# A change to a kernel

A Trainium2 kernel in raw Bass. Each change is traced through the code before it is run; then its result is given, and at the end why.

## The inputs

From the reference program:

~~~python
kernel_name = 'mk_gnn_resnorm_d1_gnn_r8_15c3ff'
~~~

The reference program's inputs, by name, type and shape:

~~~text
x: float32 [1250, 768]
src: int32 [41250]
dst: int32 [41250]
edge_weight1: float32 [41250, 1]
L0_gnn_W_ah: float32 [768, 768]
L0_gnn_b_ah: float32 [768]
L0_gnn_W0: float32 [768, 768]
L0_gnn_a_src0: float32 [4, 192]
L0_gnn_a_dst0: float32 [4, 192]
L0_gnn_b0: float32 [768]
L0_gnn_W1: float32 [768, 768]
L0_gnn_a_src1: float32 [4, 192]
L0_gnn_a_dst1: float32 [4, 192]
L0_gnn_b1: float32 [768]
L0_gnn_W2: float32 [768, 768]
L0_gnn_a_src2: float32 [4, 192]
L0_gnn_a_dst2: float32 [4, 192]
L0_gnn_b2: float32 [768]
L0_gnn_W_out: float32 [2304, 768]
L0_gnn_b_out: float32 [768]
~~~

## The kernel

This version passes the check below. Parts that the changes do not touch are left out, as marked.

~~~python
from contextlib import ExitStack
import concourse.bass as bass
from concourse import mybir
N, D = 1250, 768
LAYERS, HEADS = 3, 4
C = D // HEADS
EDGES = 41250
SLOPE = 0.2
EPS = 1e-05
PT = 125
NT = N // PT
KP = 128
KT = D // KP
LH = LAYERS * HEADS
WD = 12
NW = -(-N // WD)
NP = NW * WD
MC = NT * WD
UNITS = [(w, min(w + 2, NW)) for w in range(0, NW, 2)]
NU = len(UNITS)
BANKS = [(w, min(w + 4, NW)) for w in range(0, NW, 4)]
NG = len(BANKS)
CPW = 4
EPR = 2
SLOT = KP * CPW
# ... lines 26 to 28 left out
GE = 33
GP = EDGES // (PT * GE)
PASSES = -(-EDGES // MORE)
BLOCKS = CPW // EPR * 2
BATCHES = [(0, 4, 4), (4, 8, 12), (12, 20, 24), (24, 32, 40), (40, 52, 60), (60, 76, 84), (84, 96, NW)]
WIDEST = max(z - a for a, m, z in BATCHES)
ONES = 3
RING = 250
# ... lines 37 to 48 stand in the diff
HW = C + 1
PAIRS = LH // 2
DEFER = LH - 3
# ... lines 52 to 66 stand in the diff
HEAD_START = 3
SPLIT = range(8, 15)
FEAT = 6
# ... lines 70 to 72 left out
PK = 2 * C // KP
WO_ORDER = list(range(HI_FIRST)) + list(SPLIT) + [k for k in range(HI_FIRST, LAYERS * KT) if k not in SPLIT]
OK = LAYERS * KT
PSLOTS = 5
XSLOTS = 2
VSLOTS = 3
NOBODY = -3.0e38
ROWS16 = (slice(0, 112), slice(112, PT))
HUGE = 1.0e30
# ... lines 82 to 90 stand in the diff
    return min(2 * bank_of(b) + 3, NU - 1)
def in_block(d):
    return min(d // PT, NT - 1)
def batch_of(w):
    return [i for i, (a, z) in enumerate(BATCHES) if a <= w < z][0]
def gnn_program(nc, x, xT_rows, dst, edges, W_ah, b_ah, W_all, a_all, b_all, W_out, b_out, out):
# ... lines 97 to 100 left out
    h_dram = nc.dram_tensor("h_dram", (N, LH, C), f32).ap()
    as_dram = nc.dram_tensor("as_dram", (LH, N), f32).ap()
    u_dram = nc.dram_tensor("u_dram", (2 * LH, N), f32).ap()
    xs_dram = nc.dram_tensor("xs_dram", (NT, KP, OK, PT), f32).ap()
    with ExitStack() as ctx:
        def sb(name, shape, dt=f32):
# ... lines 107 to 113 left out
        R_CNT = region("R_CNT", 6304)
        R_W = region("R_W", 11440)
        R_X1 = region("R_X1", 7504)
        R_XIN = region("R_XIN", 7616)
        R_MASK = region("R_MASK", 6256)
        R_HOUT = region("R_HOUT", 2 * D)
        R_ROWS = region("R_ROWS", OK * D - 6256 - 2 * D)
        R_EXP = region("R_EXP", 5000)
        assert at["R_W"] == at["R_CNT"] + 4 * 6304
        assert at["R_ROWS"] == at["R_MASK"] + 4 * (6256 + 2 * D)
        def rounded(name, region, start, shape):
            return nc.alloc_sbuf_tensor_at(name, [128, *shape], f32r, offset=at[region] + 4 * start)
        def view(region, start, rows, shape, dt=f32):
            size = 1
            for s in shape:
                size *= s
            words = size * (2 if dt in (f16, bf16, u16) else 4) // 4
            v = region[0:rows, start:start + words]
            if dt != f32:
                v = v.bitcast(dt)
            names = "abcd"[:len(shape)]
            if len(shape) > 1:
                v = v.rearrange(f"p ({' '.join(names)}) -> p {' '.join(names)}",
                                **dict(zip(names[1:], shape[1:])))
            return v, start + words
        cntT, _ = view(R_CNT, 0, PT, (NT, NP), u16)
        mask, _ = view(R_MASK, 0, PT, (NT, N), bf16)
# ... lines 141 to 153 left out
        reach_g, o = view(R_CNT, o, PT, (2, NW, 2), f16)
        reach, o = view(R_CNT, o, PT, (2, NW))
# ... lines 156 to 176 stand in the diff
        keys, o = view(R_EXP, o, KP, (NW, BLOCKS * EPR), f16)
        cols, o = view(R_EXP, o, KP, (PT * EPR,), f16)
        win_at, o = view(R_EXP, o, KP, (NW,))
        Wa, o = view(R_EXP, o, KP, (2, C), bf16)
        key_e, o = view(R_EXP, o, KP, (2 * CPW * WIDEST,))
        key_room = (key_e, key_j, key_t)
        e8_more, o = view(R_EXP, o, KP, (1, MORE_CPW, 2), i32)
        keys_more, o = view(R_EXP, o, KP, (1, 2 * MORE_CPW), f16)
# ... lines 185 to 193 stand in the diff
        w_raw = [view(R_W, w_at[n][1], KP, (KT, w_wide[n]))[0][:, :, 0:HALF] for n in range(PARTS)]
        asB, o = view(R_ROWS, 0, KP, (2, N))
        masked, o = view(R_ROWS, o, PT, (2, N), bf16)
        z, o = view(R_ROWS, o, PT, (2, NT, LH))
# ... lines 198 to 204 stand in the diff
        expo, _ = view(R_EXP, o, PT, (XSLOTS, N))
        uB1, o = view(R_X1, 0, KP, (2, N))
        uB = [uB0, uB1]
        masked2, o = view(R_X1, o, PT, (LATE_ROOM, N), bf16)
        uT2, o = view(R_X1, o, 2 * LH, (N,))
        z2, o = view(R_X1, o, PT, (2, NT, LH))
        att, o = view(R_XIN, 0, PT, (NT, 2 * C))
        xsT, _ = view(R_XIN, o, KP, (PK, N))
        Wo_sb = nc.alloc_sbuf_tensor_at("Wo_sb", [128, OK, D], f32, offset=at["R_MASK"])[:]
        Wo_hi = rounded("Wo_hi", "R_CNT", 0, (OK, D))
        Wo_lo = rounded("Wo_lo", "R_MASK", 0, (OK, D))
        xs_first, _ = view(R_EXP, 0, KP, (OK, PT))
        xs_raw = [view(R_W, 7576, KP, (OK, PT))[0], view(R_X1, 0, KP, (OK, PT))[0]]
        xs_hi = [rounded("xs_hi0", "R_XIN", 0, (OK, PT)), rounded("xs_hi1", "R_X1", 2504, (OK, PT))]
        xs_lo = [rounded("xs_lo0", "R_XIN", 2256, (OK, PT)), rounded("xs_lo1", "R_X1", 4760, (OK, PT))]
        early = OK - PK
        xf_hi = rounded("xf_hi", "R_EXP", 2504, (len(SPLIT), PT))
        xf_lo = rounded("xf_lo", "R_EXP", SPLIT[0] * PT, (len(SPLIT), PT))
        xf_raw = xs_first[:, SPLIT[0]:SPLIT[-1] + 1]
        xres, _ = view(R_W, 9832, PT, (2, D))
        yt, o = view(R_EXP, 2504, PT, (2, D))
        boB, _ = view(R_EXP, o, PT, (D,))
        yo, _ = view(R_XIN, 4512, PT, (2, D))
        h_outs, _ = view(R_HOUT, 0, 128, (2, D))
        h_out = h_outs[0:PT]
        ident = sb("ident", [128, 128])
        ident16 = sb("ident16", [128, 128], f16)
# ... lines 232 to 238 stand in the diff
        def score_columns(n, w):
            return w[n][:, :, HALF:w_wide[n]].rearrange("p k (w h) -> p k w h", w=2)
        s08 = sb("s08", [PT, NT, LH])
        s02 = sb("s02", [PT, NT, LH])
        amax = sb("amax", [PT, NT, LH])
# ... lines 244 to 256 left out
        ps = ctx.enter_context(nc.psum_tensor("ps", [128, 8 * BANK], f32))
        bank = lambda b: ps[:, b * BANK:(b + 1) * BANK]
        def out_at(q, t):
            return t * 256 + (3 * BANK if q == 1 and t >= 4 else 0)
        OWN_FIRST = list(range(4, NT)) + list(range(4))
# ... lines 262 to 268 stand in the diff
            first_in late_hi late_lo bo_in wo_hi wo_used wo_lo xf_hi xf_lo xs_hi xs_lo res_used y_ps y_sum stat_done std_done yo_ready chain pchain amax_done""".split()
        S = {n: sem(n) for n in names}
        x0_in = [sem(f"x0_in{i}") for i in range(G0_PARTS)]
        x_in = [sem(f"x_in{g}") for g in range(len(GROUPS))]
        wah_in = [sem(f"wah_in{m}") for m in range(KT)]
# ... lines 274 to 281 left out
        a_in = [sem(f"a_in{l}") for l in range(LAYERS)]
        wv_in = [sem(f"wv_in{i}") for i in range(VSLOTS)]
# ... lines 284 to 291 left out
        def w_half(n):
            return W_all[n // 2].rearrange("(k p) f -> p k f", p=KP)[:, :, n % 2 * HALF:(n % 2 + 1) * HALF]
# ... lines 294 to 296 left out
        def load_slots(eng, kind, w0, w1, signal):
            for a in range(w0, w1, 4):
                z = min(a + 4, w1)
                _, places = nc.values_load_multi_w_load_instructions(
                    table[0:1, a:z], engines=[kind], min_val=0, max_val=EDGES,
                    skip_runtime_bounds_check_because="the table holds EDGES less GE times a count of groups, 0 to EDGES / GE")
                for w, place in zip(range(a, z), places):
                    eng.dma_start(e8[:, w:w + 1].rearrange("p o i s -> p (o i s)"),
                                  edges[ds(place, SLOT)].rearrange("(p i) s -> p (i s)", i=CPW)).then_inc(signal, 16)
        @block.sync
        def _(sp):
            sp.dma_start(e_int, dst.rearrange("o (p e) -> p (o e)", p=PT)).then_inc(S["edges_in"], 16)
# ... lines 309 to 317 stand in the diff
                if i >= VSLOTS:
                    sp.wait_ge(S["v_made"], 2 * HEADS * (i - VSLOTS + 1))
                sp.dma_start(Wv[:, i % VSLOTS], W_all[l, k * KP:(k + 1) * KP]).then_inc(wv_in[i % VSLOTS], 16)
            sp.wait_ge(x0_in[G0_PARTS - 2], 16)
            load_a(0)
            for k in range(V_HEAD):
                load_v(0, k)
# ... lines 325 to 340 stand in the diff
                    sp.wait_ge(S["more_read"], t * NW + w + 1)
                    start = sp.value_load(table[0:1, ds(w, 1)], min_val=0, max_val=EDGES)
                    sp.dma_start(e8_more[:, 0].rearrange("p i s -> p (i s)"),
                                 edges[ds(start + t * MORE + SLOT, MORE)].rearrange("(p i) s -> p (i s)", i=MORE_CPW)
# ... lines 345 to 351 stand in the diff
                    sp.wait_ge(S["max_made"], NT * (hh - 1))
# ... lines 353 to 367 stand in the diff
            sp.wait_ge(S["u_stored"], 16)
            uu = u_dram.rearrange("(w h) n -> h w n", w=2)
            def load_u(p, q):
                sp.dma_start(uB[q], uu[ds(2 * p + q, 1)].broadcast_to((KP, 2, N))).then_inc(uB_in[q], 16)
            def load_h(p, q):
                for rows in ROWS16:
                    sp.dma_start(hB[rows, q, :, 0:C].rearrange("n t (o c) -> n t o c", o=1),
# ... lines 375 to 384 left out
            sp.wait_ge(S["h_ps"], NT * PARTS)
            load_u(0, 1)
            sp.wait_ge(h_stored[0], 32 * (LAYERS * NT // 2 + 1))
            sp.wait_ge(h_stored[1], 32 * (LAYERS * NT // 2 + 1))
# ... lines 389 to 398 left out
            def store_u(nth, h0, h1):
                sp.wait_ge(S["uT_sb"], (nth + 1) * len(GROUPS))
# ... lines 401 to 409 left out
            sp.wait_ge(S["u_used"], LH - 1)
            sp.dma_start(xs_first[:, 0:early], xs_dram[0, :, 0:early]).then_inc(S["first_in"], 16)
            sp.wait_ge(S["u_used"], LH)
# ... lines 413 to 426 left out
            sp.wait_ge(S["p_used"], PSLOTS + LH * NT)
            for t in range(2):
                load_res(t)
            sp.dma_start(boB, b_out.broadcast_to((PT, D))).then_inc(S["bo_in"], 16)
# ... lines 431 to 442 left out
        def _(pool):
# ... lines 444 to 473 left out
            pool.wait_ge(S["h_ps"], NT * (PARTS - 1))
            nc.gpsimd.memset(hB[:, :, :, C:HW], 1.0).then_inc(S["hB_ones"], 1)
# ... lines 476 to 485 left out
            pool.wait_ge(S["max_made"], LH * NT)
# ... lines 487 to 491 left out
        def _(act):
            def load_w_ah(m):
                act.dma_start(W_ah_sb[m].rearrange("p k f -> p (k f)"), W_ah[m]).then_inc(wah_in[m], 16)
            def load_x(g):
                t0, w = GROUPS[g]
                act.dma_start(xT[g].rearrange("p k n -> p (k n)"),
                              xT_rows[:, KT * PT * t0:KT * PT * (t0 + w)]).then_inc(x_in[g], 16)
            load_w_ah(0)
            for i in range(G0_PARTS):
                kk = slice(KT // G0_PARTS * i, KT // G0_PARTS * (i + 1))
                wide = GROUPS[0][1] * PT
                act.dma_start(xT[0][:, kk].rearrange("p k n -> p (k n)"),
                              xT_rows[:, kk.start * wide:kk.stop * wide]).then_inc(x0_in[i], 16)
            load_w_ah(1)
            def counts_out(i):
                w0, w1 = BANKS[i]
                d0, d1 = WD * w0, min(WD * w1, N)
                act.wait_ge(S["win_done"], min(2 * i + 2, NU))
                acc = bank(i % 2)[0:PT, 0:(w1 - w0) * MC].rearrange("p (x j) -> p j x", j=NT)
                nc.scalar.copy(cntT[:, :, d0:WD * w1], acc).then_inc(S["acc_free"], 1)
# ... lines 512 to 514 left out
                for a, z in ((d0, min(d1, turn)), (turn, d1)):
                    if a < z:
                        ins = nc.scalar.activation(stage[:, :, a % RING:a % RING + z - a], acc[:, :, a - d0:z - d0],
                                                   ACT.Relu, bias=1.0, scale=-1.0)
                ins.then_inc(S["stage_sb"], 1)
            def mask_out(out, first, signal):
                flat = out.rearrange("p o n -> p (o n)")
                nc.scalar.activation(flat[:, 0:8 * PT].rearrange("p (b n) -> p b n", b=2),
                                     ps[0:PT, first * BANK:(first + 2) * BANK].rearrange("p (b n) -> p b n", b=2)[:, :, 0:4 * PT],
# ... lines 524 to 529 stand in the diff
                act.wait_ge(S["turn_ps"], i + 1)
                nc.scalar.activation(x1T[:, m, o:o + w], bank(5 + i % 3)[:, 0:w], ACT.Relu, bias=b_ah_sb[:, m:m + 1])
                nc.scalar.activation(x1_hi[:, m, o:o + w], bank(5 + i % 3)[:, 0:w], ACT.Relu, bias=b_ah_sb[:, m:m + 1]
                                     ).then_inc(S["turn_sb"], 1)
# ... lines 534 to 540 stand in the diff
            for i in range(1, X1_HEAD // KT):
                x1_out(i)
            for un in range(NU):
                if un % 2 or un == NU - 1:
# ... lines 545 to 551 left out
            x1_out(x1_upto(NU - 1) // KT)
            act.wait_ge(S["mask_mm"], NT)
            mask_out(mask[:, NT - 1:NT], 2, S["mask_ready"])
            def round_w(n):
# ... lines 556 to 569 stand in the diff
                act.wait_ge(S["consts_made"], 5)
                more, each = passes(act)
# ... lines 572 to 580 left out
            act.sem_inc(h_stored[1], 32)
            def shifts_out(first, place):
# ... lines 583 to 592 stand in the diff
                for t in range(NT):
                    i, slot = 5 * c + t // 2, (5 * c + t // 2) % 2
# ... lines 595 to 601 stand in the diff
                                   bank((2 * c + t) % 4)[0:PT, 0:HALF]).then_inc(S["h_sb"], 1)
                    if t % 2:
# ... lines 604 to 608 left out
                                          ).then_inc(h_stored[slot], 16)
                    if t == RAW_AT and 1 <= n < PARTS - 1:
# ... lines 611 to 630 stand in the diff
                n = 2 * NT * p + r
                act.wait_ge(S["x_ready"], n + 1)
# ... lines 633 to 638 left out
            for n in range(PARTS):
                h_part(n)
            def head_out(p, q):
# ... lines 642 to 644 left out
                for t in range(NT):
                    o = out_at(q, t)
                    nc.scalar.activation(att[:, t, q * C:(q + 1) * C], ps[0:PT, o:o + C], ACT.Copy,
                                         scale=rinv[:, q, t:t + 1]).then_inc(S["out_evac"], 1)
            def features(p, k):
                if k == 0:
                    act.wait_ge(S["xs_free"], p + 1)
                    nc.scalar.copy(b_pair[:], b_all_sb[:, ds(PK * p, PK)]).then_inc(S["b_pair_sb"], 1)
# ... lines 653 to 657 left out
            def pair(p, last, nth=None):
# ... lines 659 to 669 left out
                if last:
                    act.wait_ge(S["p_ready"], LH * NT)
# ... lines 672 to 677 left out
            def round_wo(k):
                nc.scalar.copy(Wo_hi[:, k], Wo_sb[:, k]).then_inc(S["wo_hi"], 1)
# ... lines 680 to 688 left out
            act.wait_ge(S["p_used"], PSLOTS + LH * NT)
            nc.scalar.copy(xf_hi[:], xf_raw).then_inc(S["xf_hi"], 1)
# ... lines 691 to 693 left out
            nc.scalar.copy(xs_hi[1][:, 0:early], xs_raw[1][:, 0:early]).then_inc(S["xs_hi"], 1)
            act.wait_ge(S["attT_sb"], 9 * PAIRS + 1)
            nc.scalar.copy(xs_hi[1][:, early:OK], xsT[:, :, PT:2 * PT]).then_inc(S["late_hi"], 1)
            for k in WO_ORDER[HI_FIRST + len(SPLIT):]:
                round_wo(k)
            for t in range(NT):
                if 2 <= t + 1 < NT:
# ... lines 701 to 704 left out
                    nc.scalar.copy(xs_hi[(t + 1) % 2][:], xs_raw[(t + 1) % 2]).then_inc(S["xs_hi"], 1)
# ... lines 706 to 708 left out
        def _(dve):
# ... lines 710 to 722 left out
            groups = e_f.rearrange("p (g e) -> p g e", e=GE)
# ... lines 724 to 740 left out
            nc.vector.tensor_scalar(table[0:1, 0:NW], bank(3)[0:1, 0:NW], -float(GE), float(EDGES), ALU.mult, ALU.add
                                    ).then_inc(S["table_sb"], 1)
            def reduce_v(l, k):
                i = KT * l + k
                if k == 0:
                    dve.wait_ge(a_in[l], 16)
                dve.wait_ge(wv_in[i % VSLOTS], 16 * (i // VSLOTS + 1))
                for w in range(2):
                    for h in range(HEADS):
                        m = 2 * HEADS * i + HEADS * w + h
                        col = w * LH + l * HEADS + h
# ... lines 752 to 758 stand in the diff
                wide = count * chunks
                e8f = room[0][:, 0:2 * wide].rearrange("p (w s i) -> p w s i", w=count, s=2)
# ... lines 761 to 783 left out
            for i, (w0, mid, w1) in enumerate(BATCHES):
# ... lines 785 to 788 left out
                for un in range(w0 // 2, -(-w1 // 2)):
                    wa, wz = UNITS[un]
                    if un >= ONES:
                        dve.wait_ge(S["win_done"], un - ONES + 1)
# ... lines 793 to 804 left out
            def more_counts():
# ... lines 806 to 809 left out
                with dve.Fori(0, more) as t:
                    with dve.Fori(0, each) as w:
# ... lines 812 to 823 left out
                        acc = bank(7)[0:PT, 256:256 + MC].rearrange("p (x j) -> p j x", j=NT)
                        step(nc.vector.tensor_tensor(part, acc, part, ALU.add))
                        for second in range(2):
                            dve.wait_ge(S["more_mm"], 2 * nth + second + 1)
                            nc.vector.tensor_scalar(stage_more, cntT[:, :, ds(block_of(dve, w, second) * PT, PT)], 0.0, None,
# ... lines 829 to 835 stand in the diff
                dve.wait_ge(S["w_hi"], n + 1)
                nc.vector.tensor_tensor(Wl_lo[n][:, :, 0:HALF], w_raw[n], Wl_hi[n][:, :, 0:HALF].bitcast(f32), ALU.subtract
                                        ).then_inc(S["w_lo"], 1)
            def rest_v(n):
# ... lines 840 to 863 stand in the diff
            def shifts(h0, h1, z):
                ad = asad[:, :, LH + h0:LH + h1]
# ... lines 866 to 871 left out
                link(nc.vector.tensor_tensor(u[:, :, h0:h1], ad, z0, ALU.subtract))
                link(nc.vector.tensor_tensor(u[:, :, LH + h0:LH + h1], z1, z0, ALU.subtract))
# ... lines 874 to 887 left out
            def weight_tile(p, r):
                p, r = p + r // (2 * NT), r % (2 * NT)
                dve.wait_ge(S["exp_done"], 2 * NT * p + r + XSLOTS + 1)
                nc.vector.scalar_tensor_tensor(out=prob[r % PSLOTS], in0=prob[r % PSLOTS], scalar=HUGE,
                                               in1=cntT[:, r % NT, 0:N], op0=ALU.min, op1=ALU.mult
                                               ).then_inc(S["p_ready"], 1)
            def invert(p, q):
                dve.wait_ge(S["p_used"], 2 * NT * p + NT * (q + 1) + PSLOTS)
                dve.wait_ge(S["out_evac"], NT * (2 * p + q + 1) + 1)
                for t0, t1 in ((0, 4), (4, NT)):
                    o = out_at(q, t0)
                    ins = nc.vector.tensor_scalar(rsum[:, q, t0:t1], ps[0:PT, o:o + (t1 - t0) * 256]
                                                  .rearrange("p (t w) -> p t w", w=256)[:, :, C], 1e-16, None, ALU.add)
                ins.then_inc(S["rsum_sb"], 1)
                dve.wait_ge(S["rsum_sb"], 2 * p + q + 1)
                nc.vector.reciprocal(rinv[:, q], rsum[:, q]).then_inc(S["rinv_sb"], 1)
            dve.wait_ge(S["mask_ready"], 2 * NT + 1)
            for hh in range(DEFER):
                dve.wait_ge(asB_in[hh % 2], 16 * (hh // 2 + 1))
                for b in range(NT):
# ... lines 908 to 914 stand in the diff
                    nc.vector.tensor_tensor_reduce(out=masked[:, i % 2], in0=mask[:, b], in1=asB[0:PT, hh % 2], scale=1.0,
                                                   scalar=NOBODY, op0=ALU.add, op1=ALU.max,
                                                   accum_out=amax[:, b, hh:hh + 1]).then_inc(S["max_made"], 1)
                if hh == ROUND_A - 1:
                    for w in range(2):
                        link(nc.vector.memset(u[:, :, w * LH + ROUND_A:(w + 1) * LH], 0.0))
                    shifts(0, ROUND_A, z)
            def late_max(nth):
                hh, b = DEFER + nth // NT, nth % NT
                if b == 0:
                    dve.wait_ge(asB_in[hh % 2], 16 * (hh // 2 + 1))
                dve.wait_ge(S["max_made"], NT * DEFER + nth - LATE_ROOM + 1)
                nc.vector.tensor_tensor_reduce(out=masked2[:, nth % LATE_ROOM], in0=mask[:, b], in1=asB[0:PT, hh % 2], scale=1.0,
                                               scalar=NOBODY, op0=ALU.add, op1=ALU.max,
                                               accum_out=amax[:, b, hh:hh + 1]).then_inc(S["max_made"], 1)
            def pair(p, last):
                for r in range(EARLY + 1, (2 * NT if last else 2 * NT + EARLY + 1)):
# ... lines 932 to 936 left out
                    if p == 2 and r == ROUND_B_AT:
                        dve.wait_ge(S["uT_ps"], len(GROUPS))
                        shifts(ROUND_A, ROUND_B, z)
                    if p == PAIRS - 2 and r == ROUND_C_AT:
                        dve.wait_ge(S["uT_ps"], 2 * len(GROUPS))
# ... lines 942 to 950 left out
            dve.wait_ge(S["h_ps"], NT * PARTS)
# ... lines 952 to 955 left out
            def rest_wo(k):
                dve.wait_ge(S["wo_hi"], WO_ORDER.index(k) + 1)
# ... lines 958 to 968 left out
            nc.vector.tensor_tensor(xf_lo[:], xf_raw, xf_hi[:].bitcast(f32), ALU.subtract).then_inc(S["xf_lo"], 1)
# ... lines 970 to 972 left out
            nc.vector.tensor_tensor(xs_lo[1][:, 0:early], xs_raw[1][:, 0:early], xs_hi[1][:, 0:early].bitcast(f32),
                                    ALU.subtract).then_inc(S["xs_lo"], 1)
            dve.wait_ge(S["late_hi"], 1)
            nc.vector.tensor_tensor(xs_lo[1][:, early:OK], xsT[:, :, PT:2 * PT], xs_hi[1][:, early:OK].bitcast(f32),
                                    ALU.subtract).then_inc(S["late_lo"], 1)
# ... lines 978 to 1013 left out
        def _(pe):
            mm = nc.tensor.matmul
# ... lines 1016 to 1023 left out
            def unit(u):
# ... lines 1025 to 1031 left out
                if u % 2 or u == NU - 1:
# ... lines 1033 to 1036 left out
                    for a, z in zip(cuts, cuts[1:]):
                        ins = mm(own[:, a - d0:z - d0, a // PT], ident16[0:PT, 0:PT], ident16[0:PT, a % PT:a % PT + z - a],
                                 start=False, stop=(z == d1), skip_group_check=True)
                ins.then_inc(S["win_done"], 1)
            def mask_block(part, first, signal):
                for j in range(NT):
                    o = (first + j // 4) * BANK + j % 4 * PT
                    ins = mm(ps[0:PT, o:o + PT], part[:, j], ident16[0:PT, 0:PT], start=True, stop=True)
                ins.then_inc(signal, 1)
            def x1_step(s):
                i, k = s // KT, s % KT
                m, g = X1_ORDER[i]
                o, w = GROUPS[g][0] * PT, GROUPS[g][1] * PT
                if k == 0:
# ... lines 1051 to 1062 stand in the diff
                x1_step(s)
            pe.wait_ge(S["reach_sb"], 1)
            for w in range(2):
                ins = nc.tensor.transpose(bank(2)[0:NW, w * 128:w * 128 + PT], reach[:, w], ident[0:PT, 0:PT])
            ins.then_inc(S["reachT_ps"], 1)
            pe.wait_ge(S["ab_sb"], 1)
            mm(bank(3)[0:1, 0:NW], ab[:, 0:1], ident[0:NW, 0:NW], start=True, stop=True)
            mm(bank(3)[0:1, NW:2 * NW], ab[:, 2:3], ident[0:NW, 0:NW], start=True, stop=True).then_inc(S["rows_ps"], 1)
            for s in range(KT // G0_PARTS, X1_HEAD):
                x1_step(s)
            for un in range(NU):
# ... lines 1074 to 1090 left out
            TERMS = ((x1_hi, Wl_hi), (x1_hi, Wl_lo), (x1_lo, Wl_hi))
            def h_product(n, t, k, i, last):
                xx, ww = TERMS[i]
                return mm(bank((2 * (n % 2) + t) % 4)[0:PT, 0:w_wide[n]], xx[:, k, t * PT:(t + 1) * PT], ww[n][:, k],
                          start=(k == 0 and i == 0), stop=last, skip_group_check=True)
            def h_products(n, t, blocks):
                for k in blocks:
# ... lines 1098 to 1114 stand in the diff
                    pe.wait_ge(S["asad_sb"], NT * n + g + w)
                    for tt in range(w):
                        ins = nc.tensor.transpose(bank(5 + GROUPS.index((g, w)))[0:heads.stop - heads.start, tt * PT:(tt + 1) * PT],
                                                  asad[:, g + tt, heads], ident[0:PT, 0:PT])
                    ins.then_inc(S["asT_ps"], 1)
            def more_counts():
                pe.sem_inc(S["more_mm"], 1)
                more, each = passes(pe)
                pe.wait_ge(S["turn_sb"], x1_whole(KT - 1))
                pe.wait_ge(S["h_sb"], 3)
                with pe.Fori(0, more) as t:
                    with pe.Fori(0, each) as w:
                        nth = t * NW + w
                        pe.wait_ge(S["more_ones"], nth + 1)
                        edge_products(bank(7)[0:PT, 256:256 + MC], ones_more, MORE_CPW, True, True).then_inc(S["more_ps"], 1)
# ... lines 1130 to 1140 left out
            pe.wait_ge(S["stage_sb"], NG)
            def h_part(n):
# ... lines 1143 to 1156 stand in the diff
                    if n == 0 and t < 3:
# ... lines 1158 to 1165 stand in the diff
                        ins = h_products(n, t, range(KT // 2, KT))
                    else:
                        ins = h_products(n, t, range(KT))
# ... lines 1169 to 1176 stand in the diff
                pe.wait_ge(S["amax_done"], count)
                for i, (g, w) in enumerate(GROUPS):
                    for tt in range(w):
                        ins = nc.tensor.transpose(bank(5 + i)[0:2 * LH, tt * PT:(tt + 1) * PT], u[:, g + tt],
                                                  ident[0:PT, 0:PT])
                    ins.then_inc(S["uT_ps"], 1)
            for n in range(PARTS):
                h_part(n)
            pe.wait_ge(S["uT_sb"], len(GROUPS))
            pe.wait_ge(S["h_sb"], 4 + PARTS * NT)
# ... lines 1187 to 1224 left out
            def pair(p, last, nth=None):
                for r in range(FEAT, 2 * NT if last else 2 * NT + FEAT):
                    if nth is not None and r == NT:
                        pe.wait_ge(S["uT_sb"], (nth + 1) * len(GROUPS))
# ... lines 1229 to 1245 left out
            pe.wait_ge(S["out_evac"], NT * LH + 1)
            for k in range(OK):
# ... lines 1248 to 1252 left out
                if k in SPLIT:
                    pe.wait_ge(S["xf_lo"], 1)
                    pe.wait_ge(S["wo_lo"], WO_ORDER.index(k) + 1)
# ... lines 1256 to 1273 left out
            for t in range(1, NT):
# ... lines 1275 to 1279 left out
                if t < NT - 1:
                    for k in range(OK):
                        if t == 1:
                            pe.wait_ge(S["wo_lo"], WO_ORDER.index(k) + 1)
# ... lines 1284 to 1296 left out
_OUT = (N, D)
def kernel(**inputs):
# ... lines 1299 to 1305 left out
    xT = i["x"].T.reshape(KT, KP, N).transpose(1, 0, 2)
    xT = np.concatenate([xT[:, :, t * PT:(t + w) * PT].reshape(KP, KT * w * PT) for t, w in GROUPS], axis=1)
# ... lines 1308 to 1320 left out
    args = [nc.dram_tensor(k, v.shape, mybir.dt.from_np(v.dtype), kind="ExternalInput").ap()
            for k, v in arrays.items()]
    args.append(nc.dram_tensor("out_0", _OUT, mybir.dt.float32, kind="ExternalOutput").ap())
# ... lines 1324 to 1326 left out
~~~

## The check

Each version is built for the chip and then run in the instruction-level simulator with its race detector on. The run must end, and the outputs must be finite and agree with the reference within bounds. A version can fail by a data race, a semaphore race, a deadlock, NaN or inf, wrong values, a read of memory that it has not written, or a refusal by the build. The simulator fills memory that was never written with NaN and refuses most reads of bytes that still belong to an earlier tile.

## Change 1, to the kernel above

~~~diff
--- before.py
+++ after.py
@@ -37,12 +37,14 @@
 X1_HEAD = 12
 V_HEAD = 1
 V_TURN = 2
-V_AHEAD = V_TURN + 2
 G0_PARTS = 3
 BANK = 512
 COLS = [(c, min(BANK, N - c)) for c in range(0, N, BANK)]
 GROUPS = [(g, min(4, NT - g)) for g in range(0, NT, 4)]
-X1_ORDER = [(m, 0) for m in range(KT)] + [(m, g) for m in range(KT) for g in (1, 2)]
+X1_ORDER = [(m, g) for g in (0, 2, 1) for m in range(KT)]
+G_AT = {0: 0, 2: KT, 1: 2 * KT}
+SLOW = 36
+SLOW_AT = 31
 X1_STEPS = KT * len(X1_ORDER)
 HALF = D // 2
 LAST = ((0, BANK), (BANK, D))
@@ -52,15 +54,18 @@
 ROUND_B = 8 + 2
 ROUND_A = 8
 ROUND_B_AT = 3
-SCORED = [2 * ROUND_A, 2 * HEADS]
+SCORED = [2 * HEADS] * LAYERS
 REST_W_AT = {(0, NT - 1): 2, (3, 0): 3, (5, 0): 4, (7, 1): 5}
 LATE_ROOM = 5
 LATE_AT = (3, 4, 5, 13, 14, 15, 16)
 LATE_IN = (7, 7, 7, 7, 2)
 ROUND_C_AT = 5
 PARTS = 2 * LAYERS
-W0_AT = 15
-V_LAST_AT = 7
+W0_AT = 16
+V0_AT = 15
+XG_AT = (6, 7)
+WG_AT = (8, 9)
+V_NEXT_AT = 8
 ROUND_AT = 5
 RAW_AT = 1
 HI_FIRST = 3
@@ -82,9 +87,9 @@
 MORE_STEPS = 6
 MAGIC = 12582912.0
 def x1_upto(u):
-    return X1_HEAD + 3 * (u + 1) // 4
+    return min(X1_HEAD + 3 * (u + 1) // 4, SLOW) + max(0, u - SLOW_AT)
 def x1_whole(m):
-    return KT + 2 * m + 2
+    return G_AT[1] + m + 1
 def bank_of(b):
     return -(-PT * (b + 1) // (4 * WD)) - 1
 def block_after(b):
@@ -156,21 +161,30 @@
         x1T, _ = view(R_X1, 0, KP, (KT, N))
         x1_lo = rounded("x1_lo", "R_X1", 0, (KT, N))
         x1_hi = rounded("x1_hi", "R_XIN", 0, (KT, N))
-        xT, o = [], 4
+        xT, o = [], 0
         for g0, w in GROUPS:
             v, o = view(R_W, o, KP, (KT, w * PT))
             xT.append(v)
-        W_ah_sb = []
+        W_ah_sb, W_ah_at = [], []
+        o += 4
         for m in range(KT - 1):
+            if m == 3:
+                key_t, o = view(R_W, o, KP, (CPW * WIDEST,))
+            W_ah_at.append(("R_W", o))
             v, o = view(R_W, o, KP, (KT, KP))
             W_ah_sb.append(v)
-        key_t, o = view(R_W, o, KP, (CPW * WIDEST,))
         stage, o = view(R_ROWS, 0, PT, (NT, RING), f16)
+        o += 6
         Wv, o = view(R_ROWS, o, KP, (VSLOTS, D))
         aB0, o = view(R_ROWS, o, KP, (2, D))
-        aB = [aB0, view(R_HOUT, 0, KP, (2, D))[0]]
+        W_ah_at.append(("R_ROWS", o))
         v, o = view(R_ROWS, o, KP, (KT, KP))
         W_ah_sb.append(v)
+        wide1 = GROUPS[1][1] * PT
+        xg_hi = rounded("xg_hi", "R_W", 0, (KT, wide1))
+        xg_lo = rounded("xg_lo", "R_W", KT * wide1, (KT, wide1))
+        wg_hi = [rounded(f"wg_hi{i}", "R_HOUT", D * i, (KT, KP)) for i in range(2)]
+        wg_lo = [rounded(f"wg_lo{m}", *W_ah_at[m], (KT, KP)) for m in range(KT)]
         key_j, o = view(R_ROWS, o, KP, (CPW * WIDEST,))
         ones, o = view(R_EXP, 0, KP, (ONES, 2 * BLOCKS * PT * EPR), f16)
         e8, o = view(R_EXP, o, KP, (NW, CPW, 2), i32)
@@ -185,9 +199,9 @@
         key_more, o = view(R_EXP, o, KP, (4 * MORE_CPW,))
         key_room_more = (key_more[:, 0:2 * MORE_CPW], key_more[:, 2 * MORE_CPW:3 * MORE_CPW], key_more[:, 3 * MORE_CPW:])
         ones_more, _ = view(R_W, 0, KP, (2 * MORE_CPW * PT,), f16)
-        asT, _ = view(R_ROWS, 2 * N, ROUND_A, (N,))
+        asT, _ = view(R_EXP, 3000, HEADS, (N,))
         w_at = [(0, 7504), (4864, 2504), (0, 7504), (4808, 2504), (0, 7504), (4808, 2504)]
-        w_wide = [HALF + v for v in SCORED] + [HALF] * (PARTS - 2)
+        w_wide = [HALF + v for v in SCORED] + [HALF] * (PARTS - LAYERS)
         Wl_hi = [rounded("Wl_hi0", "R_EXP", 0, (KT, w_wide[0]))]
         Wl_hi += [rounded(f"Wl_hi{n}", "R_W", w_at[n][0], (KT, w_wide[n])) for n in range(1, PARTS)]
         Wl_lo = [rounded(f"Wl_lo{n}", "R_W", w_at[n][1], (KT, w_wide[n])) for n in range(PARTS)]
@@ -198,7 +212,6 @@
         o += NT * PT // 2
         stage_more, _ = view(R_EXP, KT * w_wide[0] + 4, PT, (NT, PT), f16)
         uT, _ = view(R_ROWS, o, 2 * LH, (N,))
-        asT_last, _ = view(R_ROWS, o, HEADS, (N,))
         prob = [view(R_W, N * i, PT, (N,))[0] for i in range(PSLOTS)]
         hB, _ = view(R_W, 7576, PT, (2, NT, HW))
         uB0, o = view(R_EXP, 0, KP, (2, N))
@@ -232,7 +245,7 @@
         u_place = sb("u_place", [128, NT * 2 * LH])
         u = u_place[0:PT].rearrange("p (t h) -> p t h", t=NT)
         V = u_place[:, 0:KT * 2 * LH].rearrange("p (k h) -> p k h", k=KT)
-        heads_of = [slice(0, ROUND_A), slice(ROUND_A, LH)]
+        heads_of = [slice(HEADS * l, HEADS * (l + 1)) for l in range(LAYERS)]
         V_part = [V.rearrange("p k (w h) -> p k w h", w=2)[:, :, :, h] for h in heads_of]
         asad = sb("asad", [PT, NT, 2 * LH])
         asad_part = [asad[:].rearrange("p t (w h) -> p t w h", w=2)[:, :, :, h] for h in heads_of]
@@ -262,7 +275,7 @@
         names = """edges_in small_in consts_made edges_f reach_sb reachT_ps ab_sb rows_ps table_sb
             turn_ps turn_sb ones_ready win_done acc_free stage_sb mask_mm mask_ready
             more_in more_chain more_read more_ones more_ps more_stage more_mm more_mask
-            v_made v_hi v_lo x1_lo asad_sb asT_ps asT_sb as_stored
+            xg_hi xg_lo wg_hi wg_lo v_made v_hi v_lo x1_lo asad_sb asT_ps asT_sb as_stored
             max_made scores_ready b_pair_sb uT_ps uT_sb u_stored
             w_in_first w_in w_hi w_lo h_ps h_sb x_ready exp_done p_ready p_used hB_ones
             rsum_sb rinv_sb out_evac attT_ps attT_sb xs_stored xs_free u_used wo_in
@@ -309,9 +322,9 @@
             sp.dma_start(b_ah_sb[:], b_ah).then_inc(S["small_in"], 16)
             sp.dma_start(b_all_sb[:], b_all).then_inc(S["small_in"], 16)
             def load_a(l):
-                if l >= 2:
-                    sp.wait_ge(S["v_made"], 2 * HEADS * KT * (l - 1))
-                sp.dma_start(aB[l % 2].rearrange("p w f -> p (w f)"),
+                if l >= 1:
+                    sp.wait_ge(S["v_made"], 2 * HEADS * KT * l)
+                sp.dma_start(aB0.rearrange("p w f -> p (w f)"),
                              a_all[l:l + 1].rearrange("l w f -> l (w f)").broadcast_to((KP, 2 * D))).then_inc(a_in[l], 16)
             def load_v(l, k):
                 i = KT * l + k
@@ -325,16 +338,14 @@
             sp.wait_ge(S["table_sb"], 1)
             for i, (w0, mid, w1) in enumerate(BATCHES):
                 load_slots(sp, mybir.EngineType.SP, w0, mid, win_in[i])
-            for l in range(LAYERS):
-                for k in range(V_HEAD if l == 0 else 0, V_AHEAD if l == 2 else KT):
-                    load_v(l, k)
-                    if (l, k) == (0, VSLOTS):
-                        load_a(1)
-                    if (l, k) == (1, VSLOTS):
-                        load_a(2)
-                    if (l, k) == (2, 0):
-                        sp.wait_ge(S["turn_ps"], x1_whole(3))
-                        sp.dma_start(w_raw[0], w_half(0)).then_inc(S["w_in_first"], 16)
+            for k in range(V_HEAD, KT):
+                load_v(0, k)
+            for k in range(V_TURN):
+                load_v(1, k)
+            sp.wait_ge(S["turn_ps"], x1_whole(2))
+            sp.dma_start(w_raw[0], w_half(0)).then_inc(S["w_in_first"], 16)
+            load_a(1)
+            load_v(1, V_TURN)
             more, each = passes(sp)
             with sp.Fori(0, more) as t:
                 with sp.Fori(0, each) as w:
@@ -345,7 +356,12 @@
                                  ).then_inc(S["more_in"], 16)
             sp.wait_ge(S["turn_ps"], x1_whole(KT - 1))
             sp.dma_start(w_raw[1], w_half(1)).then_inc(S["w_in"], 16)
-            for k in range(V_AHEAD, KT):
+            for k in range(V_TURN + 1, KT):
+                load_v(1, k)
+            for k in range(VSLOTS - 1):
+                load_v(2, k)
+            load_a(2)
+            for k in range(VSLOTS - 1, KT):
                 load_v(2, k)
             def load_as(hh):
                 if hh >= 2:
@@ -353,15 +369,18 @@
                 sp.dma_start(asB[:, hh % 2], as_dram[hh:hh + 1].broadcast_to((KP, N))).then_inc(asB_in[hh % 2], 16)
             last = GROUPS[-1][0] * PT
             sp.wait_ge(S["asT_sb"], len(GROUPS) - 1)
-            sp.dma_start(as_dram[0:ROUND_A, 0:last], asT[:, 0:last]).then_inc(S["as_stored"], 16)
+            sp.dma_start(as_dram[0:HEADS, 0:last], asT[:, 0:last]).then_inc(S["as_stored"], 16)
             sp.wait_ge(S["asT_sb"], len(GROUPS))
-            sp.dma_start(as_dram[0:ROUND_A, last:N], asT[:, last:N]).then_inc(S["as_stored"], 16)
+            sp.dma_start(as_dram[0:HEADS, last:N], asT[:, last:N]).then_inc(S["as_stored"], 16)
             sp.wait_ge(S["as_stored"], 32)
             for hh in range(DEFER):
-                if hh == ROUND_A:
-                    sp.wait_ge(S["asT_sb"], 2 * len(GROUPS))
-                    sp.dma_start(as_dram[ROUND_A:LH], asT_last).then_inc(S["as_stored"], 16)
-                    sp.wait_ge(S["as_stored"], 48)
+                if hh >= HEADS and hh % HEADS == 0:
+                    l = hh // HEADS
+                    sp.wait_ge(S["asT_sb"], (l + 1) * len(GROUPS))
+                    sp.dma_start(as_dram[hh:hh + HEADS], asT).then_inc(S["as_stored"], 16)
+                    sp.wait_ge(S["as_stored"], 16 * (l + 2))
+                if hh == 1:
+                    sp.wait_ge(S["v_made"], 2 * HEADS * KT * LAYERS)
                 load_as(hh)
             sp.wait_ge(S["uT_sb"], len(GROUPS))
             sp.dma_start(u_dram, uT).then_inc(S["u_stored"], 16)
@@ -524,6 +543,9 @@
                                      ACT.Copy, scale=NOBODY).then_inc(signal, 1)
                 nc.scalar.activation(flat[:, 8 * PT:N], bank(first + 2)[0:PT, 0:2 * PT], ACT.Copy, scale=NOBODY
                                      ).then_inc(signal, 1)
+            def round_wah(m):
+                act.wait_ge(wah_in[m], 16)
+                nc.scalar.copy(wg_hi[m % 2][:], W_ah_sb[m]).then_inc(S["wg_hi"], 1)
             def x1_out(i):
                 m, g = X1_ORDER[i]
                 o, w = GROUPS[g][0] * PT, GROUPS[g][1] * PT
@@ -534,7 +556,15 @@
                 if i + 2 < KT:
                     load_w_ah(i + 2)
                 elif i + 2 - KT < len(GROUPS) - 1:
-                    load_x(i + 3 - KT)
+                    load_x(len(GROUPS) - 1 - (i + 2 - KT))
+                if i in XG_AT:
+                    kk = slice(KT // 2 * XG_AT.index(i), KT // 2 * (XG_AT.index(i) + 1))
+                    act.wait_ge(x_in[1], 16)
+                    nc.scalar.copy(xg_hi[:, kk], xT[1][:, kk]).then_inc(S["xg_hi"], 1)
+                if i in WG_AT:
+                    round_wah(WG_AT.index(i))
+                if G_AT[1] <= i < G_AT[1] + KT - 2:
+                    round_wah(i - G_AT[1] + 2)
             act.wait_ge(S["small_in"], 32)
             x1_out(0)
             act.wait_ge(S["table_sb"], 1)
@@ -556,14 +586,15 @@
                 act.wait_ge(S["w_in"] if n else S["w_in_first"], 16 * max(n, 1))
                 nc.scalar.copy(Wl_hi[n][:, :, 0:HALF], w_raw[n]).then_inc(S["w_hi"], 1)
             def round_v(n):
-                act.wait_ge(S["v_made"], 2 * HEADS * KT * (2 + n))
+                act.wait_ge(S["v_made"], 2 * HEADS * KT * (n + 1))
                 nc.scalar.copy(score_columns(n, Wl_hi), V_part[n]).then_inc(S["v_hi"], 1)
             for i in range(x1_upto(NU - 1) // KT + 1, len(X1_ORDER)):
                 x1_out(i)
+                if i == V0_AT:
+                    act.wait_ge(S["win_done"], NU)
+                    round_v(0)
                 if i == W0_AT:
-                    act.wait_ge(S["win_done"], NU)
                     round_w(0)
-                    round_v(0)
             act.sem_inc(S["exp_done"], XSLOTS)
             def more_masks():
                 act.sem_inc(S["more_mask"], 1)
@@ -583,10 +614,10 @@
                 for i, (g, w) in enumerate(GROUPS):
                     act.wait_ge(S["uT_ps"], first + i + 1)
                     nc.scalar.copy(place[:, g * PT:(g + w) * PT], bank(5 + i)[0:2 * LH, 0:w * PT]).then_inc(S["uT_sb"], 1)
-            def source_rows(out, first, groups):
+            def source_rows(first, groups):
                 for i, (g, w) in enumerate(groups):
                     act.wait_ge(S["asT_ps"], first + i + 1)
-                    nc.scalar.copy(out[:, g * PT:(g + w) * PT], bank(5 + GROUPS.index((g, w)))[0:out.shape[0], 0:w * PT]
+                    nc.scalar.copy(asT[:, g * PT:(g + w) * PT], bank(5 + GROUPS.index((g, w)))[0:HEADS, 0:w * PT]
                                    ).then_inc(S["asT_sb"], 1)
             def h_part(n):
                 l, c = n // 2, n % 2
@@ -595,7 +626,7 @@
                     act.wait_ge(S["h_ps"], NT * n + t + 1)
                     if t % 2 == 0:
                         act.wait_ge(h_stored[slot], 32 * (NT // 2 * l + i // 2 + 1))
-                    if n < 2:
+                    if n < LAYERS:
                         nc.scalar.copy(asad_part[n][:, t], bank((2 * c + t) % 4)[0:PT, HALF:w_wide[n]]
                                        .rearrange("p (w h) -> p w h", w=2)).then_inc(S["asad_sb"], 1)
                     nc.scalar.copy(h_out[:, slot, t % 2 * HALF:(t % 2 + 1) * HALF],
@@ -611,20 +642,20 @@
                         act.dma_start(w_raw[n + 1], w_half(n + 1)).then_inc(S["w_in"], 16)
                     if t == ROUND_AT and n < PARTS - 1:
                         round_w(n + 1)
-                    if n == 0 and t == V_LAST_AT:
-                        round_v(1)
+                    if n < LAYERS - 1 and t == V_NEXT_AT:
+                        round_v(n + 1)
                     if n == 0 and t == NT - 2:
-                        source_rows(asT, 0, GROUPS[:-1])
+                        source_rows(0, GROUPS[:-1])
                     if n == 0 and t == NT - 1:
-                        source_rows(asT, len(GROUPS) - 1, GROUPS[-1:])
-                    if n == 2 and t == 0:
-                        source_rows(asT_last, len(GROUPS), GROUPS)
+                        source_rows(len(GROUPS) - 1, GROUPS[-1:])
+                    if 2 <= n <= LAYERS and t == 0:
+                        act.wait_ge(S["as_stored"], 16 * n)
+                        source_rows(len(GROUPS) * (n - 1), GROUPS)
                     if n == 0 and t == 0:
                         more_masks()
                     if n == PARTS - 1 and t - EXP_AT in (0, 1):
                         exp_tile(0, t - EXP_AT)
                     if t == U_AT and n == PARTS - 1:
-                        act.wait_ge(S["as_stored"], 48)
                         shifts_out(0, uT)
             def exp_tile(p, r):
                 p, r = p + r // (2 * NT), r % (2 * NT)
@@ -752,7 +783,7 @@
                         if m >= 2:
                             dve.wait_ge(S["v_made"], m - 1)
                         nc.vector.tensor_tensor_reduce(out=Wa[:, m % 2], in0=Wv[:, i % VSLOTS, h * C:(h + 1) * C],
-                                                       in1=aB[l % 2][:, w, h * C:(h + 1) * C], scale=1.0, scalar=0.0,
+                                                       in1=aB0[:, w, h * C:(h + 1) * C], scale=1.0, scalar=0.0,
                                                        op0=ALU.mult, op1=ALU.add, accum_out=V[:, k, col:col + 1]
                                                        ).then_inc(S["v_made"], 1)
             def key_columns(raw, out, first, count, chunks, room, link):
@@ -829,7 +860,7 @@
                                                     ALU.is_equal).then_inc(S["more_stage"], 1)
             def rest_x1(g, m0, m1):
                 o, w = GROUPS[g][0] * PT, GROUPS[g][1] * PT
-                dve.wait_ge(S["turn_sb"], m1 if g == 0 else KT + 2 * (m1 - 1) + g)
+                dve.wait_ge(S["turn_sb"], G_AT[g] + m1)
                 nc.vector.tensor_tensor(x1_lo[:, m0:m1, o:o + w], x1T[:, m0:m1, o:o + w],
                                         x1_hi[:, m0:m1, o:o + w].bitcast(f32), ALU.subtract).then_inc(S["x1_lo"], 1)
             def rest_w(n):
@@ -840,24 +871,35 @@
                 dve.wait_ge(S["v_hi"], n + 1)
                 nc.vector.tensor_tensor(score_columns(n, Wl_lo), V_part[n], score_columns(n, Wl_hi).bitcast(f32), ALU.subtract
                                         ).then_inc(S["v_lo"], 1)
-            for l in range(2):
-                for k in range(V_HEAD if l == 0 else 0, KT):
-                    reduce_v(l, k)
+            def rest_wah(m):
+                dve.wait_ge(S["wg_hi"], m + 1)
+                dve.wait_ge(S["turn_ps"], G_AT[2] + m + 1)
+                nc.vector.tensor_tensor(wg_lo[m][:], W_ah_sb[m], wg_hi[m % 2][:].bitcast(f32), ALU.subtract
+                                        ).then_inc(S["wg_lo"], 1)
+            dve.wait_ge(S["xg_hi"], 2)
+            nc.vector.tensor_tensor(xg_lo[:], xT[1], xg_hi[:].bitcast(f32), ALU.subtract).then_inc(S["xg_lo"], 1)
+            rest_wah(0)
+            for k in range(V_HEAD, KT):
+                reduce_v(0, k)
+                rest_wah(k)
             rest_x1(0, 0, KT)
             for k in range(V_TURN - 1):
-                reduce_v(2, k)
+                reduce_v(1, k)
+            rest_v(0)
             rest_w(0)
-            rest_v(0)
-            reduce_v(2, V_TURN - 1)
+            reduce_v(1, V_TURN - 1)
+            dve.wait_ge(S["turn_ps"], x1_whole(KT - 1))
             more_counts()
             rest_x1(1, 0, KT)
             rest_x1(2, 0, KT)
             for k in range(V_TURN, KT):
-                reduce_v(2, k)
+                reduce_v(1, k)
             rest_w(1)
             rest_v(1)
+            for k in range(KT):
+                reduce_v(2, k)
             def slopes():
-                dve.wait_ge(S["asad_sb"], 2 * NT)
+                dve.wait_ge(S["asad_sb"], LAYERS * NT)
                 nc.vector.tensor_scalar(s08[:], asad[:, :, 0:LH], 1.0 - SLOPE, None, ALU.mult)
                 link(nc.vector.tensor_scalar(s02[:], asad[:, :, 0:LH], SLOPE, None, ALU.mult))
                 dve.sem_inc(S["scores_ready"], 1)
@@ -908,7 +950,9 @@
                     i = NT * hh + b
                     if (hh, b) in REST_W_AT:
                         rest_w(REST_W_AT[hh, b])
-                    if (hh, b) == (4, 0):
+                        if REST_W_AT[hh, b] < LAYERS:
+                            rest_v(REST_W_AT[hh, b])
+                    if (hh, b) == (6, 0):
                         slopes()
                     if i >= 2:
                         dve.wait_ge(S["max_made"], i - 1)
@@ -1051,12 +1095,19 @@
                     if i >= 3:
                         pe.wait_ge(S["turn_sb"], i - 2)
                     pe.wait_ge(wah_in[m], 16)
-                    if g > 0:
+                    if g == 2:
                         pe.wait_ge(x_in[g], 16)
+                    if g == 1:
+                        pe.wait_ge(S["xg_lo"], 1)
+                        pe.wait_ge(S["wg_lo"], m + 1)
                 if i == 0 and k % (KT // G0_PARTS) == 0:
                     pe.wait_ge(x0_in[k // (KT // G0_PARTS)], 16)
-                ins = mm(bank(5 + i % 3)[:, 0:w], W_ah_sb[m][:, k], xT[g][:, k],
-                         start=(k == 0), stop=(k == KT - 1))
+                out = bank(5 + i % 3)[:, 0:w]
+                if g != 1:
+                    ins = mm(out, W_ah_sb[m][:, k], xT[g][:, k], start=(k == 0), stop=(k == KT - 1))
+                else:
+                    for n, (ww, xx) in enumerate(((wg_hi[m % 2], xg_hi), (wg_hi[m % 2], xg_lo), (wg_lo[m], xg_hi))):
+                        ins = mm(out, ww[:, k], xx[:, k], start=(k == 0 and n == 0), stop=(k == KT - 1 and n == 2))
                 if k == KT - 1:
                     ins.then_inc(S["turn_ps"], 1)
             for s in range(KT // G0_PARTS):
@@ -1098,17 +1149,17 @@
                     for i in range(3):
                         ins = h_product(n, t, k, i, k == blocks[-1] and i == 2)
                 return ins
-            def hi_terms(t):
-                for i in range(2):
-                    if i == 1:
-                        pe.wait_ge(S["w_lo"], 1)
-                        pe.wait_ge(S["v_lo"], 1)
-                    for k in range(KT):
-                        h_product(0, t, k, i, False)
-            def lo_terms(t):
-                pe.wait_ge(S["x1_lo"], 1 + (t >= 4) + (t >= 8))
+            def terms(t, i, last=False):
+                if i == 0:
+                    pe.wait_ge(S["w_hi"], 1)
+                    pe.wait_ge(S["v_hi"], 1)
+                if i == 1:
+                    pe.wait_ge(S["w_lo"], 1)
+                    pe.wait_ge(S["v_lo"], 1)
+                if i == 2:
+                    pe.wait_ge(S["x1_lo"], 1 + (t >= 4) + (t >= 8))
                 for k in range(KT):
-                    ins = h_product(0, t, k, 2, k == KT - 1)
+                    ins = h_product(0, t, k, i, last and k == KT - 1)
                 return ins
             def source_turn(n, heads, groups):
                 for g, w in groups:
@@ -1143,14 +1194,16 @@
                 pe.wait_ge(S["w_hi"], n + 1)
                 if n == 0:
                     pe.wait_ge(S["v_hi"], 1)
-                    hi_terms(0)
-                    hi_terms(3)
-                    lo_terms(0).then_inc(S["h_ps"], 1)
+                    terms(0, 0)
+                    terms(3, 0)
+                    terms(0, 2)
+                    terms(0, 1, True).then_inc(S["h_ps"], 1)
+                    terms(3, 1)
                     more_counts()
                 else:
                     pe.wait_ge(S["w_lo"], n + 1)
-                if n == 1:
-                    pe.wait_ge(S["v_lo"], 2)
+                if 1 <= n < LAYERS:
+                    pe.wait_ge(S["v_lo"], n + 1)
                 for t in range(1 if n == 0 else 0, NT):
                     if n > 0 or t > 3:
                         pe.wait_ge(S["h_sb"], NT * n + t + 1)
@@ -1158,8 +1211,9 @@
                         ins = h_products(n, t, range(KT - t, KT))
                     elif n == 0:
                         if t > 3:
-                            hi_terms(t)
-                        ins = lo_terms(t)
+                            terms(t, 0)
+                            terms(t, 1)
+                        ins = terms(t, 2, True)
                     elif n == 1 and t == 0:
                         h_products(n, t, range(KT // 2))
                         source_turn(0, heads_of[0], GROUPS[-1:])
@@ -1169,8 +1223,8 @@
                     ins.then_inc(S["h_ps"], 1)
                     if n == 0 and t == NT - 2:
                         source_turn(0, heads_of[0], GROUPS[:-1])
-                    if n == 2 and t == 0:
-                        source_turn(1, heads_of[1], GROUPS)
+                    if 2 <= n <= LAYERS and t == 0:
+                        source_turn(n - 1, heads_of[n - 1], GROUPS)
                     if t == U_AT and n == PARTS - 1:
                         shifts(1)
             def shifts(count):
~~~

### Trace

1. Hunks in order.
   - Constants: X1_ORDER runs groups 0, 2, 1; G_AT, SLOW, V0_AT and the rounding points are new; SCORED becomes 8 for three layers.
   - x1_upto and x1_whole are redefined.
   - Views: xT starts at R_W 0; key_t sits between W_ah 2 and 3; xg_hi/xg_lo, wg_hi/wg_lo are new; one aB0.
   - asT moves to R_EXP 3000 with 4 rows; asT_last is gone; heads_of is per layer.
   - Semaphores xg_hi, xg_lo, wg_hi, wg_lo are added.
   - SP: new order for load_a, load_v, w_raw[0], per-layer asT stores.
   - ACT: round_wah, xg_hi, round_v per layer, source_rows per layer.
   - DVE: xg_lo, rest_wah, reordered reduce_v and rest_v.
   - PE: three-term x1 products for group 1, terms(), three source_turn calls.

2. Layout of R_W in words. xT is 0..3000, 3000..6000, 6000..7500; `o += 4` gives 7504. W_ah 0..2 end at 9808, key_t (4*24 = 96) at 9904, W_ah 3..4 at 11440, exactly the region. In R_ROWS: stage 1250, then 1256, Wv to 3560, aB0 to 5096, W_ah 5 to 5864, key_j to 5960, under 18*768-7792 = 6032. All starts are multiples of 8 words. wg_hi is two times 768 = R_HOUT.

3. Does xg_hi overwrite xT[0] too soon? It is written at i = 6, 7, after x1_out waits `turn_ps` 7; turns 1..6 are all of group 0. xg_lo is subtracted in place over xT[1] after `dve.wait_ge(S["xg_hi"], 2)`; PE no longer reads xT[1]. load_x gives group 2 at i = 4 and group 1 at i = 5, so `x_in[1]` arrives. That order is safe.

4. wg_lo[m] lies on W_ah_sb[m]. rest_wah waits `wg_hi` m+1 (ACT has read it) and `turn_ps` 6+m+1 (group 2's product with m is done, group 0's earlier). PE for group 1 waits `wg_lo` m+1.
   wg_hi has two buffers: round_wah(2) runs at i = 12 after turn 13, whose product used m = 0 and had waited for DVE's wg_lo. round_wah(5) is at i = 15, after turn 16 (m = 3). Both readers are covered.

5. w_raw[0], 7504..9848, covers W_ah 0..2 and part of key_t. SP waits `x1_whole(2)` = 15, so m = 2 of group 1 is done. x1_upto(52) = 36+21 = 57 steps, under 90, so all units, and with them the key_t reads, precede it. rest_v(0) now writes columns 384..391 of each 392-word row before rest_w(0); the DMA and rest_w touch columns 0..383, so they are disjoint. w_raw[1] (from 2504) waits turn 18, so xg is finished.

6. Is x1_hi of group 1 ready for h tiles 4..7? round_w(0) comes at i = 16, before x1_out(17), so `w_hi` alone does not prove it. PE's `more_counts` precedes t = 4 and holds `pe.wait_ge(S["turn_sb"], x1_whole(KT - 1))` = 18, unconditionally. Tiles 0 and 3 are in group 0, finished earlier on ACT, which the Trainium skill describes as strict FIFO (PSUM page). rest_x1 waits 6, 18, 12 for g = 0, 1, 2, and all three fit X1_ORDER.

7. Is there a cycle among SP, DVE, ACT and PE?
   - DVE: reduce_v(0,1..5) alternates with rest_wah. load_v(0,4) waits v_made 16, load_v(0,5) 24, load_v(1,0) 32, load_v(1,1) 40; each is met by an earlier reduce_v. rest_wah(5) needs wg_hi 6, at ACT i = 15, which needs turn 16, which needs only wg_lo 4.
   - round_v(0) at i = 15 waits v_made 48; reduce_v(0,5) precedes rest_wah(5).
   - reduce_v(1,0) needs a_in[1]; SP needs turn 15 and v_made 48. Both come.
   - DVE waits turn 18 before more_counts; PE turn 17 needs wg_lo 6, already issued. No cycle shows here.

8. Later waits. round_v(1) at n = 0, t = 8 wants v_made 96; DVE does reduce_v(1,2..5) after rest_x1, before rest_w(1). rest_w(1) needs w_hi 2 from t = 5, and rest_v(1) needs t = 8. reduce_v(2) follows; load_a(2) waits 96. round_v(2) at n = 1, t = 8 wants 144, before DVE's (0,9) point where rest_w(2), rest_v(2) want w_hi 3 and v_hi 3. PE n = 2 waits v_lo 3. At (3,0) rest_w(3) wants n = 2, t = 5, which can run.

9. asT, 3000..4250 of R_EXP, covers e8 (3000..3840) and keys (3840..4260). Their last DVE reads lead to `win_done`, long before source_rows. cols (4260) and Wa (4490) stay clear, so more_counts and reduce_v are untouched. Wl_hi0 takes 0..2352 and stage_more 2356..2981. round_v(0) waits `win_done` NU, so ones is free.

10. Reuse of asT per layer. as_stored is 32 after layer 0, 48, then 64. ACT at n = 2 waits 32 and at n = 3 waits 48. SP's layer 1 store comes at hh = 4, after load_as(3), which needs max_made 20; DVE needs only the (0,9) point for that. No cycle with act n = 3.
   The removed wait of 48 before shifts_out guarded asT_last under uT; that alias is gone. The expo writes come after uB loads, which SP issues after waiting 64.

11. asB[:,1] is 1250..2500 and meets Wv from 1256; `if hh == 1` waits v_made 144. asB[:,0] ends at 1250, where stage ended. masked lies over Wv slot 2 and aB0, written by DVE after its own reduce_v. V shares u, but u's memset is at hh = 7, after rest_v(2). aB0 reloads wait 48 and 96.

12. PSUM. Group 1 keeps bank 5+i%3 with start on the first term only and stop on the last. terms(0, 0), (0, 2), (0, 1, True) and terms(3, 0), (3, 1), later (3, 2, True), open banks 0 and 3 once each. source_turn(1) and (2) write banks 5..7 after h_sb waits of n = 2 and 3; with the offset of 4 implied by `4 + PARTS * NT`, ACT has passed the previous source_rows. Wide output is 392, under 512. slopes at (6,0) wants asad_sb 30, reached in n = 2.
   Wl for n = 2 at 0..2352 and 7504..9856 misses n = 1 at 2504..4856 and 4864..7216.

13. Lines not shown: the PE and ACT unit loops (545 to 551, 1074 to 1090) that consume x1_upto. It stays monotone (36 at u = 31, 37 at u = 32) and ends three steps short of a turn, 57 against 60.

14. Weighing: no printed line fails. The riskiest access is x1_hi of group 1 read by the h products, closed by PE's wait for turn_sb 18; next is the asT reuse, closed by ACT's `16 * n` wait. The remaining risk lies in the unseen loops. The forecast is a pass.

Verdict before the run: it passes the check (chance of passing: 80 in 100).

### Result

The version failed with a data race.

~~~text
RaceCondition: Single-core race (core 0)
WRITE(R_ROWS) without proper synchronization with prior op READ(R_ROWS) which is DVE instruction #427, but this WRITE is only synchronized with DVE instructions through #426.
Prior Instruction I-3573 : DVE TENSOR_TENSOR_REDUCE wait:S[v_made]>=141 out=[dt.bfloat16@R_EXP_set+8980:[[10000, 128], [1, 192]], dt.float32@u_place_set+142:[[240, 128], [1, 1]]] in=[dt.float32@R_ROWS_set+3176:[[6032, 128], [1, 192]], dt.float32@R_ROWS_set+4712:[[6032, 128], [1, 192]], 0, 1] isa_opcode=174 verify=True op_name=TENSOR_TENSOR_REDUCE rd1_en=True subdim=0 shape=CustomDveShape.TTSS imm2=0.0 row=1 perf_max=0 stateful=False 
Current Instruction I-3579 : DVE TENSOR_TENSOR_REDUCE_ADD_MAX out=[dt.bfloat16@R_ROWS_set+6250:[[12064, 125], [1, 1250]], dt.float32@amax_set+12:[[120, 125], [1, 1]]] in=[dt.bfloat16@R_MASK_set+1250:[[12512, 125], [1, 1250]], dt.float32@R_ROWS_set:[[6032, 125], [1, 1250]], -300000000000000000000000000000000000000, 1] isa_opcode=174 verify=True op_name=TENSOR_TENSOR_REDUCE_ADD_MAX rd1_en=True subdim=0 shape=CustomDveShape.TTSS imm2=0.0 row=2 perf_max=0 stateful=False 
~~~

## Trying a fix

The message names two DVE instructions on R_ROWS. The prior one waits for v_made 141, so it is m = 142 of reduce_v: it reads Wv slot 2 at words 3176 to 3368. The current one writes masked[:, 1], words 3125 to 3750. Step 11 takes DVE program order after reduce_v as enough, but completion has to be waited for. The last reduce_v call waits for v_made 142 at m = 143, which covers m = 0 to 141 only. Before the change, rest_v(1) followed reduce_v(2), and its v_hi rested on round_v(1) waiting for 144. The change moves reduce_v(2) behind rest_v(1), so that cover is lost. DVE must wait for all 144 increments before the maxima. One wait after the layer 2 loop covers m = 142 and 143, both readers under masked[:, 1].

~~~diff
--- before.py
+++ after.py
@@ -899,4 +899,5 @@
             for k in range(KT):
                 reduce_v(2, k)
+            dve.wait_ge(S["v_made"], 2 * HEADS * KT * LAYERS)
             def slopes():
                 dve.wait_ge(S["asad_sb"], LAYERS * NT)
~~~

The wait for 144 covers m = 142 and 143, so every read of Wv and aB0 has ended before masked is written. All 144 increments come from DVE instructions already issued, so it adds no deadlock and takes no space. The u memset over V is covered separately: slopes waits for asad_sb 30, which needs v_lo 3. The remaining risk is a second race in the moved regions or the left-out loops, which the first one hid. Chance of passing: 80 in 100.

The patched version passed the check.

The pass confirms that the missing completion wait was the only fault the check still found; the patched version was not run on a chip. The patch cures the fault, keeps the whole change and adds one wait on DVE. The same wait beside the one for `mask_ready` would serve too.

## Why change 1 failed

The rule that decides the case comes from the message: program order on DVE does not synchronise this write with the earlier read. What protected these lines before the change was the `v_hi` wait in `rest_v(1)`; `asB_in[0]` also came behind the layer 2 reductions. After it, neither `mask_ready` nor `asB_in[0]` implies that they have ended, and SP's wait for them stands at hh = 1.

On a chip likely only the checker objects: the Trainium skill's VectorE page reports stale data for read-after-write, cured by one intervening op, while this is a write after a read, and the last reduction and the b = 0 maximum stand between. Not run.

The trace in hindsight. Step 11 went wrong: "masked lies over Wv slot 2 and aB0, written by DVE after its own reduce_v." It found the overlap and closed it by program order, assuming without checking that order on DVE means completion. The printed DVE lines from `reduce_v(2, k)` to `for hh in range(DEFER)` show no wait for the last reductions, the message confirms that none stands in the left-out ones, and the diff shows that block moving from before `rest_v(1)` to after it. The patched version supplies that wait.

Step 11 also omits Wv slot 1: masked starts at word 2500, inside 2024..2792. Those reads end at m = 135 and are covered by the later waits. Step 14 ranked the x1_hi access and the asT reuse as riskiest and missed this one.

Step 7 also miscounts in "PE turn 17 needs wg_lo 6": turn 17 is m = 4 of group 1 and needs `wg_lo` 5, and it is turn 18, m = 5, that needs 6. Its conclusion stands, since DVE issues `rest_wah(5)` before its wait for turn 18. The 57 steps in step 5 and the 96 and 144 waits in step 8 hold on recount.

To carry over. When a change moves a block of same-engine instructions behind the wait that used to follow it, recount which of its last increments any later wait still covers before its buffers are overwritten. A rolling `m - 1` wait leaves the final two instructions unproved.
